# A change to a kernel

A Trainium2 kernel in Tile. Each change is traced through the code before it is run; then its result is given, and at the end why.

## The kernel

This version passes the check below. Parts that the changes do not touch are left out, as marked.

~~~python
import math
from contextlib import ExitStack
import numpy as np
import concourse.bass as bass
import concourse.bacc as bacc
import concourse.tile as tile
from concourse import mybir
from concourse.bass_utils import run_bass_kernel_spmd
from concourse.masks import make_identity
from concourse._compat import with_exitstack
F32 = mybir.dt.float32
I32 = mybir.dt.int32
U32 = mybir.dt.uint32
F32R = mybir.dt.float32r
BF16 = mybir.dt.bfloat16
AF = mybir.ActivationFunctionType
ALU = mybir.AluOpType
AX = mybir.AxisListType
PSUM = bass.MemoryType.PSUM
P = 128
T = 256
H = 16
D = 8
BT = 4
BLK = BT * P
E0, FF = 8, 512
E1 = 15
HID = 384
GRP = 4
EPS = 1e-5
NEG = -1e30
ROWS = ("b_v0", "b_c", "gamma", "beta", "b_v3", "b_proj", "b_router", "b_r2")
def head_of(m, j):
    return 8 * (m // 2) + 2 * j + m % 2
PERM = np.array([D * head_of(m, j) + d for m in range(4) for j in range(4) for d in range(D)])
def tables(nb):
# ... lines 37 to 46 left out
    which, sign = (p % D) % (D // 2), np.where(p % D < D // 2, f(1), f(-1))
    t["turn"] = (np.cos(ang2).astype(f)[:, which] + np.sin(ang2).astype(f)[:, which] * sign).T
    shift = np.stack([-((inner == 2 * m) | (inner == 2 * m + 1)).astype(f) for m in range(4)], 1)
    own = {"shift": np.repeat(shift[:, :, None], P, 2)}
# ... lines 51 to 59 left out
    own["fixed"] = np.broadcast_to(np.tile(fixed.reshape(1, 1, P), (1, 2, 1)), (P, 2, P))
# ... lines 61 to 63 left out
    t["place"] = p[:, None].astype(f)
    t["tiles"] = np.broadcast_to(np.arange(64, dtype=f), (P, 64))
    t["upper"] = (p[:, None] < p[None, :]).astype(f)
    t["pick8"] = np.broadcast_to(np.arange(E0, 0, -1, dtype=f), (P, E0))
    t["pick15"] = np.broadcast_to(np.arange(E1, 0, -1, dtype=f), (P, E1))
    at, n = {}, 0
    for k, v in t.items():
        at[k] = (n, n + v.shape[1])
        n += v.shape[1]
    return np.ascontiguousarray(np.concatenate(list(t.values()), 1), dtype=f), at, own
@with_exitstack
def four_layers(ctx: ExitStack, tc: tile.TileContext, a: dict, out: bass.AP, at: dict):
    nc = tc.nc
    V, S, G, PE = nc.vector, nc.scalar, nc.gpsimd, nc.tensor
    N = a["x"].shape[0]
    NT = N // P
    NBLK = N // BLK
    CAP = max(math.ceil(N * 2 * 1.25 / E0), 1)
    const = ctx.enter_context(tc.tile_pool(name="const", bufs=1))
    wts = ctx.enter_context(tc.tile_pool(name="wts", bufs=1))
    work = ctx.enter_context(tc.tile_pool(name="work", bufs=2))
    small = ctx.enter_context(tc.tile_pool(name="small", bufs=3))
    ps = ctx.enter_context(tc.tile_pool(name="ps", bufs=1, space=PSUM))
    dram = ctx.enter_context(tc.tile_pool(name="dram", bufs=2, space=bass.MemoryType.DRAM))
    def two_banks(name):
        return ps.tile([P, 2, BLK], F32, tag="s", bufs=3, name=name)
    def one_bank(name):
        return ps.tile([P, BLK], F32, tag="o", bufs=1, name=name)
    def av_bank(name):
        return ps.tile([P, BLK], F32, tag="av", bufs=1, name=name)
    xb = [const.tile([P, BT, P], F32, tag=f"x{i}", name=f"x{i}") for i in range(NBLK)]
    def load_x(i):
        nc.sync.dma_start(
            xb[i], a["x"][i * BLK : (i + 1) * BLK, :].rearrange("(t p) d -> p t d", p=P)
        )
    def load(name, shape=None, src=None, dtype=F32, tag=None):
        src = a[name] if src is None else src
        t = wts.tile(list(shape or src.shape), dtype, tag=tag or name, name=name)
        nc.sync.dma_start(t, src)
        return t
    for i in range(NBLK):
        load_x(i)
    tab = load("tables")
    def c(name):
        return tab[:, at[name][0] : at[name][1]]
    cols = load("cols")
    rows_w = a["rows"].shape[1]
    rows_t = load("rows", (P, rows_w), a["rows"].partition_broadcast(P))
    row = {}
    n = 0
# ... lines 114 to 128 left out
    ident = const.tile([P, P], F32, tag="ident", name="ident")
    make_identity(nc, ident)
    ones = const.tile([P, P], F32, tag="ones", name="ones")
    V.memset(ones, 1.0)
    vaug = []
    for i in range(2):
        t = const.tile([P, BT, H // 2, 48], F32, tag=f"vaug{i}", name=f"vaug{i}")
# ... lines 136 to 140 left out
    for i in range(2):
        t = const.tile([P, 2, P], F32, tag=f"maxs{i}", name=f"maxs{i}")
        nc.sync.dma_start(t, a["fixed"])
        maxs.append(t)
    def rounded(name):
        raw = work.tile(list(a[name].shape), F32, tag="e", bufs=4, name=f"{name}_raw")
        nc.sync.dma_start(raw, a[name])
        t = const.tile(list(a[name].shape), F32R, tag=name, name=name)
        G.tensor_copy(t, raw)
        return t
    shift, shift3, slopes = rounded("shift"), rounded("shift3"), rounded("slopes")
    half = {}
    for name in ("ident", "later", "laterT"):
        src = ident
        if name in a:
            src = work.tile([P, P], F32, tag="e", bufs=4, name=f"{name}_raw")
            nc.sync.dma_start(src, a[name])
        half[name] = const.tile([P, P], BF16, tag=f"{name}16", name=f"{name}16")
        G.tensor_copy(half[name], src)
    def inverse_root(var, n, name):
        def thin(tag, dtype=F32):
            return small.tile([P, n], dtype, tag=tag, bufs=2, name=f"{tag}_{name}")
# ... lines 163 to 166 left out
        for _ in range(3):
# ... lines 168 to 171 left out
        return y
    def normalize(srcs, dst_of, name):
        n = len(srcs) * BT
        mv = small.tile([P, n, 2], F32, tag="mv", name=f"mv_{name}")
        for i, src in enumerate(srcs):
            st = small.tile([P, BT, 6], F32, tag="bnst", name=f"bnst_{name}_{i}")
            for t in range(BT):
                V.bn_stats(st[:, t, :], src[:, t, :])
                V.bn_aggr(mv[:, i * BT + t, :], st[:, t, :])
        rs = inverse_root(mv[:, :, 1], n, name)
        for i, src in enumerate(srcs):
            dst = dst_of(i)
            for t in range(BT):
                k = i * BT + t
                V.tensor_scalar(
                    dst[:, t, :], src[:, t, :], mv[:, k, 0:1], rs[:, k : k + 1], ALU.subtract, ALU.mult
                )
    xn, xT = {}, {}
    def transposed(l, i):
        tr = one_bank(f"trx{l}_{i}_{nc.next_id()}")
        for t in range(BT):
            PE.transpose(tr[:, t * P : (t + 1) * P], xn[l, i][:, t, :], ident)
        tag, bufs = ("xT", 2) if l % 2 == 0 else ("xTo", 2)
        xT[l, i] = work.tile([P, BLK], F32, tag=tag, bufs=bufs, name=f"xT{l}_{i}_{nc.next_id()}")
        S.copy(xT[l, i], tr)
    def pre_norm(l, i):
        tag, bufs = ("xn", NBLK) if l < 3 else ("xno", 1)
        xn[l, i] = work.tile([P, BT, P], F32, tag=tag, bufs=bufs, name=f"xn{l}_{i}")
        normalize([xb[i]], lambda k: xn[l, i], f"{l}_{i}")
        transposed(l, i)
    def route(l, n, ne, k, logits, bias, pick, gates, chosen=None):
        nm = f"{l}_{n}_{nc.next_id()}"
        all_ = work.tile([P, 2, 2 * n * ne], F32, tag="e", bufs=4, name=f"all_{nm}") if l == 0 else None
        def wide(tag):
            if all_ is None:
                return small.tile([P, n, ne], F32, tag=tag, bufs=1, name=f"{tag}_{nm}")
            k = ("lg", "pr", "cur", "sel").index(tag)
            return all_.rearrange("p a (b n e) -> p (a b) n e", b=2, e=ne)[:, k]
        def thin(tag):
            return small.tile([P, n], F32, tag=tag, bufs=2, name=f"{tag}_{nm}")
        def over(x):
            return x.unsqueeze(2).to_broadcast([P, n, ne])
        def along(x):
            return x.unsqueeze(1).to_broadcast([P, n, ne])
        lg = wide("lg")
        if bias is None:
            V.tensor_copy(lg, logits)
        else:
            V.tensor_tensor(lg, logits, along(bias), ALU.add)
        mx = thin("mx")
        V.tensor_reduce(mx, lg, AX.X, ALU.max)
        V.tensor_tensor(lg, lg, over(mx), ALU.subtract)
        S.activation(lg, lg, AF.Exp)
        sm = thin("sm")
        V.tensor_reduce(sm, lg, AX.X, ALU.add)
# ... lines 227 to 231 left out
        for i in range(k):
            mx = thin("mx")
            V.tensor_reduce(mx, cur, AX.X, ALU.max)
            key = wide("lg")
            V.tensor_tensor(key, cur, over(mx), ALU.is_equal)
            V.tensor_tensor(key, key, along(pick), ALU.mult)
            mk = thin("mk")
            V.tensor_reduce(mk, key, AX.X, ALU.max)
            hot = wide("hot") if chosen is None else chosen[i]
            V.tensor_tensor(hot, key, over(mk), ALU.is_equal)
            if i < k - 1:
                nxt = wide("cur") if i == 0 else cur
# ... lines 244 to 251 left out
    def capacity(g):
        def wide(name):
            return work.tile([P, E0, NT], F32, tag="cap", bufs=3, name=name)
        def over(x):
            return x.unsqueeze(2).to_broadcast([P, E0, NT])
        def total(x, name):
            part = small.tile([P, E0], F32, tag="cap_part", name=f"part_{name}")
            V.tensor_reduce(part, x, AX.X, ALU.add)
            tot = one_bank(f"tot_{name}")
            PE.matmul(tot[:, :E0], ones, part, start=True, stop=True)
            return tot[:, :E0]
        thr = const.tile([P, E0], I32, tag="cap_thr", name="cap_thr")
        V.memset(thr, 0)
        cmp = wide("cap_cmp")
        for bit in range(29, -1, -1):
            cand = small.tile([P, E0], I32, tag="cap_cand", name=f"cand{bit}")
# ... lines 268 to 270 left out
            hit = small.tile([P, E0], I32, tag="cap_hit", name=f"hit{bit}")
# ... lines 272 to 275 left out
        above = wide("cap_above")
        V.tensor_tensor(above, g, tf, ALU.is_gt)
        V.tensor_tensor(cmp, g, tf, ALU.is_equal)
        room = const.tile([P, E0], F32, tag="cap_room", name="cap_room")
        V.tensor_scalar(room, total(above, "above"), -1.0, float(CAP), ALU.mult, ALU.add)
        run, _ = ranks(cmp, E0, NT, "cap")
# ... lines 282 to 285 left out
    def ranks(m, ne, n, name):
# ... lines 287 to 290 left out
        keep = work.tile([P, ne, n], F32, tag="pick", bufs=1, name=f"keep_{name}")
        V.memset(keep, 1.0)
        V.memset(keep[:, :, 0:1], 0.0)
        run = work.tile([P, ne, n], F32, tag="rank", bufs=1, name=f"rank_{name}")
        runf = run.rearrange("p e t -> p (e t)")
        V.tensor_tensor_scan(runf, keep.rearrange("p e t -> p (e t)"), sums[:, :w], 0.0, ALU.mult, ALU.add)
        counts = small.tile([P, ne], F32, tag="counts", bufs=2, name=f"counts_{name}")
# ... lines 298 to 303 left out
    def per_choice(hot, x, ne, n, name):
        t = work.tile([P, n, ne], F32, tag="pick", bufs=1, name=f"pick_{name}")
        V.tensor_tensor(t, hot, x.rearrange("p e t -> p t e"), ALU.mult)
        got = small.tile([P, n], F32, tag="picked", bufs=6, name=f"picked_{name}")
        V.tensor_reduce(got, t, AX.X, ALU.add)
        return got
    def indices(n, tag, name, bufs):
        return small.tile([P, n], U32, tag=tag, bufs=bufs, name=name)
    def scatter(rows, idx, l, blks, name):
        for n, i in enumerate(blks):
            for t in range(BT):
                k = n * BT + t
                yield 1.5
                x = G.indirect_dma_start(
                    out=rows[:, :], out_offset=bass.IndirectOffsetOnAxis(ap=idx[:, k : k + 1], axis=0),
                    in_=xn[l, i][:, t, :], in_offset=None, bounds_check=rows.shape[0] - 1, oob_is_err=False,
                )
                tc.add_to_no_dep_group(name, x.ins)
                tc.declare_no_dep(x.ins, group=name, reason="no row is written twice")
    def slots(name, rows, result, at_tile, w, nf, w1s, w2s, bias):
        one = len(w1s) == 1
        xs = work.tile([P, BT, P], F32, tag="xs", bufs=2, name=f"xs_{name}")
        view = lambda d: d[at_tile * P : (at_tile + w) * P, :].rearrange("(t p) d -> p t d", p=P)
        nc.sync.dma_start(xs[:, :w, :], view(rows))
        tr = one_bank(f"trs_{name}")
        for t in range(w):
            PE.transpose(tr[:, t * P : (t + 1) * P], xs[:, t, :], ident)
        xg = work.tile([P, BLK], F32, tag="xg", bufs=2, name=f"xg_{name}")
        S.copy(xg[:, : w * P], tr[:, : w * P])
        yield 0.2 * w
        if one:
            hs = []
            for f in range(0, nf, 2):
# ... lines 337 to 342 left out
                h = work.tile([P, 2, BLK], F32, tag="hT", bufs=3, name=f"h_{name}_{f}")
                S.activation(h[:, :, : w * P], ph[:, :, : w * P], AF.Relu)
                hs.append(h)
                yield 0.45 * w
            part = lambda t, f: hs[f // 2][:, f % 2, t * P : (t + 1) * P]
        else:
            ph = two_banks(f"ph_{name}")
            h = work.tile([P, 2, BLK], F32, tag="hT", bufs=3, name=f"h_{name}")
            at_ = lambda x, c: x[:, c // BT, c % BT * P : (c % BT + 1) * P]
            for t in range(w):
                for f in range(nf):
                    PE.matmul(
                        at_(ph, t * nf + f), w1s[t][:, f * P : (f + 1) * P], xg[:, t * P : (t + 1) * P],
                        start=True, stop=True,
                    )
            for t in range(w):
                for f in range(nf):
                    S.activation(at_(h, t * nf + f), at_(ph, t * nf + f), AF.Relu, bias=bias[t][:, f : f + 1])
            yield 0.25 * w * nf
            part = lambda t, f: at_(h, t * nf + f)
        po = one_bank(f"po_{name}")
        for t in range(w):
# ... lines 365 to 369 left out
        ys = work.tile([P, BT, P], F32, tag="ys", bufs=2, name=f"ys_{name}")
        S.copy(ys[:, :w, :].rearrange("p t d -> p (t d)"), po[:, : w * P])
        nc.sync.dma_start(view(result), ys[:, :w, :])
        yield 0.22 * w * nf
    def combine(i, result, choices, name):
        for t in range(BT):
            for k, (idx, gate) in enumerate(choices(t)):
                y = work.tile([P, P], F32, tag="yg", bufs=4, name=f"yg_{name}_{t}{k}")
                G.indirect_dma_start(
                    out=y, out_offset=None, in_=result[:, :],
                    in_offset=bass.IndirectOffsetOnAxis(ap=idx, axis=0),
                )
                V.scalar_tensor_tensor(xb[i][:, t, :], y, gate, xb[i][:, t, :], ALU.mult, ALU.add)
            yield 1.5
    def spread(l, i, src, name, inner):
        mem = dram.tile([P, 2, 2, BLK], F32, tag=name, name=f"{name}m_{l}_{i}")
        for rep in range(2):
            nc.sync.dma_start(mem[:, rep, :, :] if inner else mem[:, :, rep, :], src.bitcast(F32))
        return mem.rearrange("(m d) a b t -> (d a b) m t", m=4)
    def fetch(l, b, h):
        got = []
        for name, rows in zip("qk", qk[l, b // 2]):
            dst = work.tile([P, 2, T], F32R, tag=f"{name}x", bufs=5, name=f"{name}x_{l}_{b}{h}")
            at_ = b % 2 * T
            nc.sync.dma_start(dst.bitcast(F32), rows[:, 2 * h : 2 * h + 2, at_ : at_ + T])
            got.append(dst)
        fetched[l, b, h] = got
        yield 0
    def halves(l, i, s):
        return work.tile([P, 2, BLK], F32R, tag="half", bufs=1, name=f"half{s}_{l}_{i}")
    def queries_keys(l, i):
        got = []
        for s in range(2):
            x = halves(l, i, s)
            if l == 0:
                parts = []
                pqs = two_banks(f"pq{s}_{l}_{i}")
                for k, ang in enumerate(("cos", "sin")):
                    pq = pqs[:, k, :]
                    PE.matmul(
                        pq, wa0[:, (2 * s + k) * P : (2 * s + k + 1) * P], xT[l, i], start=True, stop=True
                    )
                    u = work.tile([P, BLK], F32, tag="blk", bufs=4, name=f"rope{s}{k}_{i}")
                    V.scalar_tensor_tensor(
                        u.rearrange("p (b t) -> p b t", t=T),
                        pq.rearrange("p (b t) -> p b t", t=T),
                        cols[:, 2 * s + k : 2 * s + k + 1],
                        c(ang).unsqueeze(1).to_broadcast([P, BLK // T, T]),
                        ALU.add,
# ... lines 419 to 422 left out
                f = work.tile([P, BLK], F32, tag="blk", bufs=4, name=f"rope2{s}_{i}")
                G.tensor_tensor(f, parts[0], parts[1], ALU.add)
                S.copy(x[:, 0, :], f)
                G.tensor_tensor(x[:, 1, :], f, x[:, 0, :].bitcast(F32), ALU.subtract)
            else:
                w = wa2 if l == 2 else wa3
                pq = one_bank(f"pq{s}_{l}_{i}")
                PE.matmul(pq, w[:, s * P : (s + 1) * P], xT[l, i], start=True, stop=True)
                for b in range(BLK // T):
                    k = slice(b * T, (b + 1) * T)
                    if l == 2:
                        turn = c("turn")[:, i * (BLK // T) + b : i * (BLK // T) + b + 1]
                        S.activation(x[:, 0, k], pq[:, k], AF.Copy, scale=turn)
                        V.scalar_tensor_tensor(
                            x[:, 1, k], pq[:, k], turn, x[:, 0, k].bitcast(F32), ALU.mult, ALU.subtract
                        )
                if l == 3:
# ... lines 440 to 443 left out
                    )
            got.append(spread(l, i, x, "qk"[s], s == 1))
            yield 2
        qk[l, i] = got
    def values(l, i):
        w = {0: wa0[:, 4 * P : 5 * P], 2: wa2[:, 2 * P : 3 * P], 3: wa3[:, 2 * P : 3 * P]}[l]
        pv = one_bank(f"pv{l}_{i}")
        for t in range(BT):
            PE.matmul(pv[:, t * P : (t + 1) * P], xT[l, i][:, t * P : (t + 1) * P], w, start=True, stop=True)
        va = vaug[i % 2]
        for k in range(2):
            src = pv.rearrange("p (t h k d) -> p t h k d", t=BT, k=2, d=D)[:, :, :, k, :]
            dst = va[:, :, :, 32 * k : 32 * k + D]
            if l == 2:
                V.tensor_copy(dst, src)
            else:
                b = row[f"b_v{l}"].rearrange("p (h k d) -> p h k d", k=2, d=D)[:, :, k, :]
                V.tensor_tensor(dst, src, b.unsqueeze(1).to_broadcast([P, BT, H // 2, D]), ALU.add)
        vals[l, i] = va
        yield 2
    scale = 1.0 / math.sqrt(D)
    def hide_later(s, which):
        PE.matmul(
            s.rearrange("p (g k) -> p g k", g=2)[:, :, 0:P],
            half["ident"], half[which].unsqueeze(1).to_broadcast([P, 2, P]), start=False, stop=True,
        )
    qk, vals, fetched, tops, products = {}, {}, {}, {}, {}
    def strip(j):
        return slice(32 * j, 32 * j + 32)
    def front(l, b, h):
# ... lines 474 to 476 left out
        if h == 0:
            tops[l, b] = small.tile([P, 4, 4, 2], F32, tag="mraw", bufs=2, name=f"mraw_{nm}")
        mraw = tops[l, b]
        for g in range(2):
            m = 2 * h + g
            s1 = [two_banks(f"s1_{nm}_{m}{u}") for u in range(2)]
            for q in range(2):
                for j in range(4):
                    lo = q * P if causal else q * T
                    w = P if causal and q == 0 else T
                    PE.matmul(
                        s1[j // 2][:, j % 2, lo : lo + w], qx[strip(j), g, q * P : (q + 1) * P],
                        kx[strip(j), g, :w], start=not causal or q == 0, stop=not causal,
                    )
            if causal:
# ... lines 492 to 499 left out
            for u in range(2):
                to = mraw[:, m, 2 * u : 2 * u + 2, :]
                if causal:
                    for q, (lo, hi) in enumerate(((0, P), (P, P + T))):
                        V.tensor_reduce(to[:, :, q], s1[u][:, :, lo:hi], AX.X, ALU.max)
                else:
                    V.tensor_reduce(to, s1[u].rearrange("p j (q k) -> p j q k", q=2), AX.X, ALU.max)
            yield 2.5
        if h == 0:
# ... lines 509 to 512 left out
        for q in range(2):
            V.tensor_copy(parts[:, q, :, 0:8:2].bitcast(F32R), raw[:, q])
            V.tensor_tensor(parts[:, q, :, 1:8:2], raw[:, q], parts[:, q, :, 0:8:2], ALU.subtract)
        tr = one_bank(f"trm_{nm}")
        for q in range(2):
            PE.transpose(tr[:, q * P : (q + 1) * P], mx[:, q, :], ident)
        top = tops[l, b] = work.tile([P, T], F32R, tag="top", name=f"top_{nm}")
        S.copy(top, tr[:, :T])
        yield 1
    def back(l, b, h):
# ... lines 523 to 532 left out
        def times_values(m):
            half, slot = divmod(m, 2)
            for k in range(2):
                w0 = P if causal and k else 0
                for j in range(4):
                    PE.matmul(
                        av[32 * j : 32 * j + 32, half * T + w0 : (half + 1) * T],
                        va[:, 2 * bb + k, 4 * half + j, 16 * slot : 16 * slot + 32],
                        es[m][j // 2][:, j % 2, k * T : k * T + T - w0],
                        start=k == 0 and slot == 0, stop=k == 1 and slot == 1,
                    )
        for g in range(2):
            m = 2 * h + g
            s2 = [two_banks(f"s2_{nm}_{m}{u}") for u in range(2)]
            for k in range(2):
                lo, hi = k * T, w if k else T
                for j in range(4):
                    PE.matmul(
                        s2[j // 2][:, j % 2, lo:hi], kx[strip(j), g, k * P : (k + 1) * P],
                        qx[strip(j), g, T - (hi - lo) : T], start=k == 0, stop=False,
                    )
            if causal:
                for k in range(2):
                    lo, hi = k * T, w if k else T
                    for j in range(4):
                        PE.matmul(
                            s2[j // 2][:, j % 2, lo:hi], shift3[strip(j), m, k * P : (k + 1) * P],
                            top[strip(j), T - (hi - lo) :], start=False, stop=False,
                        )
                for j in range(4):
                    hide_later(s2[j // 2][:, j % 2, :], "laterT")
            else:
                for j in range(4):
                    PE.matmul(
                        s2[j // 2][:, j % 2, :].rearrange("p (k q) -> p k q", k=2), shift[strip(j), m, :],
                        top[strip(j), :].unsqueeze(1).to_broadcast([32, 2, T]), start=False, stop=True,
                    )
            es[m] = []
            for u in range(2):
                e = work.tile([P, 2, 2 * T], F32, tag="e", bufs=4, name=f"e_{nm}_{m}{u}")
                S.activation(e[:, :, :w], s2[u][:, :, :w], AF.Exp, scale=scale)
                es[m].append(e)
            yield 2
            if g:
                times_values(m - 1)
                yield 0.5
        times_values(2 * h + 1)
        yield 0.5
        if h == 0:
            return
        avs = work.tile([P, 2 * T], F32, tag="avs", bufs=1, name=f"avs_{nm}")
        S.copy(avs, av)
        tr = av_bank(f"tra_{nm}")
        for half in range(2):
            for q in range(2):
                PE.transpose(
                    tr[:, (2 * q + half) * P : (2 * q + half + 1) * P],
                    avs[:, half * T + q * P : half * T + (q + 1) * P], ident,
                )
        t4 = tr.rearrange("p (g s r) -> p g s r", s=2, r=16)
        rc = small.tile([P, 16, 2, 1], F32, tag="rc", name=f"rc_{nm}")
        V.reciprocal(rc, t4[:, :, :, D : D + 1])
        y = work.tile([P, 2, P], F32, tag="y", name=f"y_{nm}")
        V.tensor_tensor(
            y.rearrange("p q (g s d) -> p (q g) s d", s=2, d=D), t4[:, :, :, 0:D],
            rc.to_broadcast([P, 16, 2, D]), ALU.mult,
        )
        xs = xb[i][:, 2 * bb : 2 * bb + 2, :]
        if not causal:
            V.tensor_tensor(xs, xs, y, ALU.add)
        else:
            tr = av_bank(f"try_{nm}")
            for q in range(2):
                PE.transpose(tr[:, q * P : (q + 1) * P], y[:, q, :], ident)
            yT = work.tile([P, T], F32, tag="yT", bufs=1, name=f"yT_{nm}")
            S.copy(yT, tr[:, :T])
            po = av_bank(f"poy_{nm}")
            for q in range(2):
# ... lines 611 to 613 left out
    def hide_later(s, which):
        PE.matmul(
            s.rearrange("p (g k) -> p g k", g=2)[:, :, 0:P],
            half["ident"], half[which].unsqueeze(1).to_broadcast([P, 2, P]), start=False, stop=True,
        )
    def logits_of(l, i, w, ne, po, at_tile):
        for t in range(BT):
            k = at_tile + t
            PE.matmul(po[:, k * ne : (k + 1) * ne], xT[l, i][:, t * P : (t + 1) * P], w, start=True, stop=True)
    def gates_T(l, i, g, ne):
        tr = one_bank(f"trg{l}_{i}")
        for t in range(BT):
            PE.transpose(tr[:ne, t * P : (t + 1) * P], g[:, t, :], ident)
        gT = work.tile([ne, BLK], F32, tag="gT", bufs=1, name=f"gT{l}_{i}")
        V.tensor_copy(gT, tr[:ne, :])
        return gT
    def add_rows(i, po):
        xf = xb[i].rearrange("p t d -> p (t d)")
        V.tensor_tensor(xf, xf, po, ALU.add)
    g0 = const.tile([P, E0, NT], F32, tag="g0", name="g0")
    chosen0 = [const.tile([P, NT, E0], BF16, tag=f"chosen{k}", name=f"chosen{k}") for k in range(2)]
    nothing = work.tile([P, P], F32, tag="ys", bufs=2, name="nothing")
    V.memset(nothing, 0.0)
    def empty(rows):
        n = rows.shape[0] // P
        nc.sync.dma_start(
            rows.rearrange("(t p) d -> p t d", p=P), nothing.unsqueeze(1).to_broadcast([P, n, P])
        )
    rows0 = dram.tile([E0 * CAP, P], F32, tag="rows0", bufs=1, name="rows0")
    result0 = dram.tile([E0 * CAP, P], F32, tag="result0", bufs=1, name="result0")
    empty(rows0)
    SORTED = {1: (E1, 3, 1), 2: (E0, 1, FF // P)}
    tiles, rows, results = {}, {}, {}
    for l, (ne, nk, _) in SORTED.items():
        tiles[l] = (GRP * BLK * nk - ne) // P + ne
        for g in range(NBLK // GRP):
            shape = [tiles[l] * P, P]
            rows[l, g] = dram.tile(shape, F32, tag=f"rows{l}{g}", bufs=1, name=f"rows{l}{g}")
            results[l, g] = dram.tile(shape, F32, tag=f"result{l}{g}", bufs=1, name=f"result{l}{g}")
            empty(rows[l, g])
    def route_0():
        lgs = work.tile([P, NT, E0], F32, tag="pick", bufs=1, name="lg0")
        for i in range(NBLK):
            pre_norm(0, i)
            lg = one_bank(f"lg0_{i}")
            logits_of(0, i, wr0, E0, lg, 0)
            V.tensor_copy(
                lgs[:, i * BT : (i + 1) * BT, :], lg[:, : BT * E0].rearrange("p (t e) -> p t e", e=E0)
            )
        route(
            0, NT, E0, 2, lgs, None, c("pick8"),
            g0.rearrange("p e t -> p t e"), chosen0,
        )
    taken0 = []
    def sort_0():
        yield from capacity(g0)
        m = work.tile([P, E0, NT], F32, tag="cap", bufs=3, name="kept0")
        V.tensor_scalar(m, g0, 0.0, None, ALU.is_gt)
        slot, _ = ranks(m, E0, NT, "l0")
# ... lines 673 to 675 left out
        for k in range(2):
            at_ = per_choice(chosen0[k], slot, E0, NT, f"slot{k}")
            kept = per_choice(chosen0[k], m, E0, NT, f"kept{k}")
            gate = small.tile([P, NT], F32, tag=f"gate{k}", bufs=1, name=f"gate{k}")
            V.tensor_copy(gate, per_choice(chosen0[k], g0, E0, NT, f"gate{k}"))
            V.tensor_tensor(at_, at_, kept, ALU.mult)
            back = indices(NT, f"back{k}", f"back{k}", 1)
            V.tensor_copy(back, at_)
            V.tensor_scalar(kept, kept, -float(E0 * CAP), float(E0 * CAP), ALU.mult, ALU.add)
            idx = indices(NT, f"to{k}", f"to{k}", 1)
            V.tensor_tensor(idx, at_, kept, ALU.add)
            to.append(idx)
            taken0.append((back, gate))
        yield 1
        for i in range(NBLK):
            for k in range(2):
                yield from scatter(rows0, to[k][:, i * BT : (i + 1) * BT], 0, [i], "to0")
    def expert_weights(name):
        return work.tile([P, 2 * FF + FF // P], F32, tag="we", bufs=3, name=name)
    def ffn_0():
        per = CAP // P
        for e in range(E0):
            w = expert_weights(f"we0_{e}")
            nc.sync.dma_start(w[:, : 2 * FF], a["experts_0"][e * P : (e + 1) * P, :])
            for t in range(0, per, BT):
                yield from slots(
                    f"0_{e}_{t}", rows0, result0, e * per + t, min(BT, per - t),
                    FF // P, [w[:, 0:FF]], [w[:, FF : 2 * FF]], None,
                )
    def combine_0(i):
        yield from combine(
            i, result0,
            lambda t: [(b[:, i * BT + t : i * BT + t + 1], g[:, i * BT + t : i * BT + t + 1]) for b, g in taken0],
            f"0_{i}",
        )
    lam = const.tile([P, 3], F32, tag="lam", name="lam")
    S.activation(lam[:, 0:1], cols[:, 6:7], AF.Exp, scale=-1.0)
    V.tensor_scalar(lam[:, 0:1], lam[:, 0:1], 1.0, None, ALU.add)
    V.reciprocal(lam[:, 0:1], lam[:, 0:1])
    V.tensor_scalar(lam[:, 1:2], lam[:, 0:1], -1.0, 1.0, ALU.mult, ALU.add)
    V.tensor_tensor(lam[:, 2:3], lam[:, 1:2], cols[:, 7:8], ALU.mult)
    gates, chosen, backs, ks, whose = {}, {}, {}, {}, {}
    def new_group(l, g):
        ne, nk, _ = SORTED[l]
        n = GRP * BT
        gates[l, g] = small.tile([P, n, ne], F32, tag=f"gates{l}", bufs=2, name=f"gates{l}_{g}")
        chosen[l, g] = [
            small.tile([P, n, ne], BF16, tag=f"hot{l}{k}", bufs=2, name=f"hot{l}{k}_{g}") for k in range(nk)
        ]
    def recurrence(i):
        pre_norm(1, i)
        lg = one_bank(f"lg1_{i}")
        logits_of(1, i, wr1, E1, lg, 0)
        at_ = i % GRP * BT
        if at_ == 0:
            new_group(1, i // GRP)
        own = gates[1, i // GRP][:, at_ : at_ + BT, :]
        route(
            1, BT, E1, 3, lg[:, : BT * E1].rearrange("p (t e) -> p t e", e=E1), row["b_router"],
            c("pick15"), own, [hot[:, at_ : at_ + BT, :] for hot in chosen[1, i // GRP]],
        )
        yield 3
        pb = one_bank(f"pb_{i}")
        PE.matmul(pb, wbc[:, 0:P], xT[1, i], start=True, stop=True)
        v = work.tile([P, BLK], F32, tag="blk", bufs=4, name=f"v1_{i}")
        S.activation(v, pb, AF.Identity, bias=lam[:, 2:3], scale=lam[:, 1:2])
        h = work.tile([P, BLK], F32, tag="blk", bufs=4, name=f"h1_{i}")
        for b in range(BLK // T):
# ... lines 744 to 752 left out
        z = work.tile([P, BT, P], F32, tag="blk", bufs=4, name=f"z_{i}")
        V.tensor_tensor(z, xn[1, i], po.rearrange("p (t d) -> p t d", t=BT), ALU.add)
        G.tensor_tensor(z, z, row["b_c"].unsqueeze(1).to_broadcast([P, BT, P]), ALU.add)
        yield 2
        normalize([z], lambda k: z, f"z_{i}")
        G.tensor_tensor(z, z, row["gamma"].unsqueeze(1).to_broadcast([P, BT, P]), ALU.mult)
        G.tensor_tensor(z, z, row["beta"].unsqueeze(1).to_broadcast([P, BT, P]), ALU.add)
        G.tensor_tensor(xb[i], xb[i], z, ALU.add)
        yield 1
    def shared_1(i):
        cw = small.tile([P, BT, E1 + 1], F32, tag="cw", bufs=2, name=f"cw_{i}")
# ... lines 764 to 768 left out
        h = work.tile([P, BLK], F32, tag="blk", bufs=4, name=f"h1s_{i}")
        S.activation(h, ph, AF.Relu, bias=cols[:, 8:9])
# ... lines 771 to 778 left out
    def prepare_2(k):
# ... lines 780 to 784 left out
        at_ = k % GRP * BT
# ... lines 786 to 788 left out
        route(
            2, BT, E0, 1, lg[:, : BT * E0].rearrange("p (t e) -> p t e", e=E0), row["b_r2"],
            c("pick8"), g, [hot[:, at_ : at_ + BT, :] for hot in chosen[2, k // GRP]],
        )
        yield 2
# ... lines 794 to 800 left out
    def sort(l, g):
        ne, nk, _ = SORTED[l]
# ... lines 803 to 805 left out
        m = work.tile([P, ne, n], F32, tag="cap", bufs=3, name=f"m_{nm}")
        flip = lambda x: x.rearrange("p t e -> p e t")
        V.tensor_copy(m, flip(hots[0]))
        for hot in hots[1:]:
            V.tensor_tensor(m, m, flip(hot), ALU.add)
        slot, counts = ranks(m, ne, n, nm)
        def per_expert(tag, dtype=F32):
            return small.tile([P, ne], dtype, tag=tag, bufs=2, name=f"{tag}_{nm}")
# ... lines 814 to 821 left out
        yield 2
        backs[l, g], ks[l, g] = [], []
        for k, hot in enumerate(hots):
            back = indices(n, f"back{l}{k}", f"back{k}_{nm}", 2)
            V.tensor_copy(back, per_choice(hot, slot, ne, n, f"s{k}_{nm}"))
            gate = small.tile([P, n], F32, tag=f"gate{l}{k}", bufs=2, name=f"gate{k}_{nm}")
            V.tensor_copy(gate, per_choice(hot, flip(gates[l, g]), ne, n, f"g{k}_{nm}"))
            backs[l, g].append(back)
            ks[l, g].append((back, gate))
        nt = tiles[l]
        past = work.tile([P, nt, ne], BF16, tag="pick", bufs=1, name=f"past_{nm}")
        V.tensor_tensor(
            past, c("tiles")[:, :nt].unsqueeze(2).to_broadcast([P, nt, ne]),
            ends.unsqueeze(1).to_broadcast([P, nt, ne]), ALU.is_ge,
        )
        of = small.tile([P, nt], F32, tag=f"of{l}", bufs=1, name=f"of_{nm}")
        V.tensor_reduce(of, past, AX.X, ALU.add)
        V.tensor_scalar(of, of, float(ne - 1), float(P), ALU.min, ALU.mult)
        whose[l, g] = indices(nt, f"whose{l}", f"whose_{nm}", 2)
        V.tensor_scalar(whose[l, g], of, c("place"), None, ALU.add)
        yield 2
        for j in range(GRP):
            for back in backs[l, g]:
                yield from scatter(
                    rows[l, g], back[:, j * BT : (j + 1) * BT], l, [g * GRP + j], f"to{l}{g}"
                )
    def sorted_experts(l, g):
        _, _, nf = SORTED[l]
# ... lines 850 to 853 left out
        for j in range(0, tiles[l], at_once):
            n = min(at_once, tiles[l] - j)
            ws = []
            for k in range(n):
# ... lines 858 to 867 left out
            yield from slots(
                f"{l}_{g}_{j}", rows[l, g], results[l, g], j, n, nf, [w[:, 0:each] for w in ws],
                [w[:, each : 2 * each] for w in ws], [w[:, 2 * each :] for w in ws],
            )
    def combine_sorted(l, i):
        g, at_ = i // GRP, i % GRP * BT
        yield from combine(
            i, results[l, g],
            lambda t: [(b[:, at_ + t : at_ + t + 1], w[:, at_ + t : at_ + t + 1]) for b, w in ks[l, g]],
            f"{l}_{i}",
        )
    w3 = {}
    def weights_3():
        w3[0] = wts.tile([P, 3, HID], F32, tag="w3", name="w3")
        for k in range(3):
            raw = work.tile([P, HID], I32, tag="blk", bufs=4, name=f"w3i{k}")
            nc.sync.dma_start(raw, a["ffn_3"][:, k * HID : (k + 1) * HID])
            V.tensor_scalar(w3[0][:, k, :], raw, float(np.float32(1.0 / 127.0)), None, ALU.mult)
    nh = HID // P
    def prepare_3(k):
        pre_norm(3, k)
        yield 2
        yield from queries_keys(3, k)
    def ffn_3(i):
        hs = wts.tile([P, nh, BLK], F32, tag="h3", name=f"h3_{i}")
        for f in range(nh):
            s = slice(f * P, (f + 1) * P)
            pp = two_banks(f"pp_{i}_{f}")
            pg, pu = pp[:, 0, :], pp[:, 1, :]
            PE.matmul(pg, w3[0][:, 0, s], xT[3, i], start=True, stop=True)
            PE.matmul(pu, w3[0][:, 1, s], xT[3, i], start=True, stop=True)
            t = work.tile([P, BLK], F32, tag="blk", bufs=4, name=f"t3_{i}_{f}")
            S.activation(t, pg, AF.Tanh, scale=0.5)
            V.scalar_tensor_tensor(t, t, 1.0, pg, ALU.add, ALU.mult)
            V.tensor_tensor(hs[:, f, :], pu, t, ALU.mult)
# ... lines 903 to 910 left out
        yield 2
    done = set()
    def prepare_0(k):
        transposed(0, k)
        yield 1
        yield from queries_keys(0, k)
    def values_of(l, k):
        yield from values(l, k)
        if l == 3:
            G.tensor_tensor(
                xb[k], xb[k], row["b_proj"].unsqueeze(1).to_broadcast([P, BT, P]), ALU.add
            )
    def finish(k):
        nc.sync.dma_start(
            out[k * BLK : (k + 1) * BLK, :].rearrange("(t p) d -> p t d", p=P), xb[k]
        )
        yield 0
    def weights():
        weights_3()
        yield 0
    blocks = range(NBLK)
    of = lambda g: range(g * GRP, (g + 1) * GRP)
    lanes_of = {}
    def task(lane, name, steps, *needs):
        lanes_of.setdefault(lane, []).append((name, steps, [n for n in needs if n]))
    heads = [(l, b) for l in (0, 2, 3) for b in range(N // T)]
    attended = lambda l, k: [("back", l, 2 * k, 1), ("back", l, 2 * k + 1, 1)]
    whole = lambda l, k: attended(l, k) + [("combine", l, k)]
    for n, (l, b) in enumerate(heads):
        k = b // 2
        for h in range(2):
            old = 2 * n + h - 5
            freed = ("back", *heads[old // 2], old % 2) if old >= 0 else None
            task("fetch", ("fetch", l, b, h), fetch(l, b, h), ("qk", l, k), freed)
            task(
                "front", ("front", l, b, h), front(l, b, h), ("fetch", l, b, h),
                ("back", *heads[n - 2], 1) if n >= 2 else None,
            )
            task("back", ("back", l, b, h), back(l, b, h), ("front", l, b, 1), ("values", l, k))
        if b % 2 == 0:
            task(
                "values", ("values", l, k), values_of(l, k), ("qk", l, k),
                ("back", *heads[n - 3], 1) if n >= 4 else None,
            )
            then = [("fetch", *heads[n - 3], 1), ("values", heads[n - 4][0], heads[n - 4][1] // 2)] if n >= 4 else []
            if l == 0:
                task("prep", ("qk", 0, k), prepare_0(k), *then)
            elif l == 2:
                task("prep2", ("qk", 2, k), prepare_2(k), ("combine", 1, k), ("shared", 1, k), ("sort", 1, k // GRP), *then)
            else:
                task(
                    "prep3", ("qk", 3, k), prepare_3(k), *whole(2, k), ("weights", 3, 0), *then,
                    ("feed", 3, k - 2) if k > 1 else ("shared", 1, NBLK - 1),
                )
    for k in blocks:
        task("prep", ("recur", 1, k), recurrence(k), *whole(0, k), ("shared", 1, k - 2) if k > 1 else None)
        task("shared", ("shared", 1, k), shared_1(k), ("recur", 1, k))
        task("feed3", ("feed", 3, k), ffn_3(k), ("qk", 3, k))
        task("feed3", ("finish", 3, k), finish(k), *attended(3, k))
    task("feed", ("sort", 0, 0), sort_0(), ("route", 0, 0))
    task("feed", ("feed", 0, 0), ffn_0())
    for k in blocks:
        task("feed", ("combine", 0, k), combine_0(k))
    for l in (1, 2):
        for g in range(NBLK // GRP):
            name = ("recur", 1) if l == 1 else ("qk", 2)
            task("sort", ("sort", l, g), sort(l, g), *[(*name, k) for k in of(g)])
            task("feed", ("feed", l, g), sorted_experts(l, g), ("sort", l, g))
            for k in of(g):
                task("feed", ("combine", l, k), combine_sorted(l, k))
    task("prep3", ("weights", 3, 0), weights(), ("shared", 1, 0))
    lanes_of["prep3"].insert(0, lanes_of["prep3"].pop())
    route_0()
    done.add(("route", 0, 0))
    lanes = [[0.0, lane] for lane in lanes_of.values()]
    while any(lane for _, lane in lanes):
        ready = [x for x in lanes if x[1] and all(d in done for d in x[1][0][2])]
        assert ready, [x[1][0] for x in lanes if x[1]]
        now = min(x[0] for x in ready)
        for x in lanes:
            if x not in ready:
                x[0] = max(x[0], now)
        x = min(ready, key=lambda x: x[0])
        name, steps, _ = x[1][0]
        try:
            x[0] += next(steps)
        except StopIteration:
            done.add(name)
            x[1].pop(0)
def expert_rows(w1, w2, b1=None):
    e, d, f = w1.shape
    got = [w1, w2.reshape(e, f // P, P, d).transpose(0, 2, 1, 3).reshape(e, P, f)]
    if b1 is not None:
        got.append(b1.reshape(e, f // P, P).transpose(0, 2, 1))
    return np.concatenate(got, 2).reshape(e * P, -1)
def layout(i):
    cat, asc = np.concatenate, np.ascontiguousarray
    nb = i["L0_attn_x"].shape[0]
    swap = np.arange(P) ^ 1
    w, b = i["L0_attn_W_qkv"], i["L0_attn_b_qkv"]
    q, k, v = w[:P][PERM], w[P : 2 * P][PERM], w[2 * P :]
    bq, bk, bv = b[:P][PERM], b[P : 2 * P][PERM], b[2 * P :]
    w3, b3 = i["L3_attn_W_attn"], i["L3_attn_b_attn"]
    a = {
        "x": i["L0_attn_x"].reshape(nb * T, P),
        "tables": tables(nb)[0],
        **tables(nb)[2],
        "cols": np.stack(
            [bq, bq[swap], bk, bk[swap], b3[:P][PERM], b3[P : 2 * P][PERM], i["L1_attn_log_lambda_raw"],
             i["L1_attn_bb"], i["L1_ffn_sb1"]], 1,
        ),
        "rows": cat(
            [bv, i["L1_attn_bc"], i["L1_attn_gamma"], i["L1_attn_beta"], b3[2 * P :], i["L3_attn_b_proj"],
             i["L1_ffn_router_b"], i["L2_ffn_br"]]
# ... lines 1025 to 1045 left out
def kernel(**inputs):
# ... lines 1047 to 1050 left out
    for name, x in layout(inputs).items():
        arrays[f"in_{name}"] = x
        args[name] = nc.dram_tensor(f"in_{name}", x.shape, mybir.dt.from_np(x.dtype), kind="ExternalInput").ap()
    out = nc.dram_tensor("out_0", (shape[0] * T, P), F32, kind="ExternalOutput").ap()
# ... lines 1055 to 1059 left out
~~~

## The check

Each version is built for the chip and then run in the instruction-level simulator with its race detector on. The run must end, and the outputs must be finite and agree with the reference within bounds. A version can fail by a data race, a semaphore race, a deadlock, NaN or inf, wrong values, a read of memory that it has not written, or a refusal by the build. The simulator fills memory that was never written with NaN and refuses most reads of bytes that still belong to an earlier tile. Tile gives a tile its slot at its first write; tiles of one tag take their slots in the order in which the code first writes them, while other ready work may be reordered; a deadlock over slots is found when the kernel is built.

## Change 1, to the kernel above

~~~diff
--- before.py
+++ after.py
@@ -85,6 +85,14 @@
     small = ctx.enter_context(tc.tile_pool(name="small", bufs=3))
     ps = ctx.enter_context(tc.tile_pool(name="ps", bufs=1, space=PSUM))
     dram = ctx.enter_context(tc.tile_pool(name="dram", bufs=2, space=bass.MemoryType.DRAM))
+    last = {}
+    def in_turn(tag, x):
+        if tag in last:
+            tc.add_manual_dep(
+                x.ins, last[tag].ins.name,
+                mybir.DependencyInfo(mybir.DependencyClass.NoSync, mybir.DependencyReason.DATA), reason="in turn",
+            )
+        last[tag] = x
     def two_banks(name):
         return ps.tile([P, 2, BLK], F32, tag="s", bufs=3, name=name)
     def one_bank(name):
@@ -193,7 +201,7 @@
             PE.transpose(tr[:, t * P : (t + 1) * P], xn[l, i][:, t, :], ident)
         tag, bufs = ("xT", 2) if l % 2 == 0 else ("xTo", 2)
         xT[l, i] = work.tile([P, BLK], F32, tag=tag, bufs=bufs, name=f"xT{l}_{i}_{nc.next_id()}")
-        S.copy(xT[l, i], tr)
+        in_turn(tag, S.copy(xT[l, i], tr))
     def pre_norm(l, i):
         tag, bufs = ("xn", NBLK) if l < 3 else ("xno", 1)
         xn[l, i] = work.tile([P, BT, P], F32, tag=tag, bufs=bufs, name=f"xn{l}_{i}")
@@ -391,7 +399,7 @@
         for name, rows in zip("qk", qk[l, b // 2]):
             dst = work.tile([P, 2, T], F32R, tag=f"{name}x", bufs=5, name=f"{name}x_{l}_{b}{h}")
             at_ = b % 2 * T
-            nc.sync.dma_start(dst.bitcast(F32), rows[:, 2 * h : 2 * h + 2, at_ : at_ + T])
+            in_turn("fetch", nc.sync.dma_start(dst.bitcast(F32), rows[:, 2 * h : 2 * h + 2, at_ : at_ + T]))
             got.append(dst)
         fetched[l, b, h] = got
         yield 0
@@ -570,7 +578,7 @@
             es[m] = []
             for u in range(2):
                 e = work.tile([P, 2, 2 * T], F32, tag="e", bufs=4, name=f"e_{nm}_{m}{u}")
-                S.activation(e[:, :, :w], s2[u][:, :, :w], AF.Exp, scale=scale)
+                in_turn("e", S.activation(e[:, :, :w], s2[u][:, :, :w], AF.Exp, scale=scale))
                 es[m].append(e)
             yield 2
             if g:
@@ -982,21 +990,31 @@
     lanes_of["prep3"].insert(0, lanes_of["prep3"].pop())
     route_0()
     done.add(("route", 0, 0))
-    lanes = [[0.0, lane] for lane in lanes_of.values()]
-    while any(lane for _, lane in lanes):
-        ready = [x for x in lanes if x[1] and all(d in done for d in x[1][0][2])]
-        assert ready, [x[1][0] for x in lanes if x[1]]
-        now = min(x[0] for x in ready)
-        for x in lanes:
-            if x not in ready:
-                x[0] = max(x[0], now)
-        x = min(ready, key=lambda x: x[0])
-        name, steps, _ = x[1][0]
-        try:
-            x[0] += next(steps)
-        except StopIteration:
-            done.add(name)
-            x[1].pop(0)
+    tasks = {name: steps for lane in lanes_of.values() for name, steps, _ in lane}
+    order = []
+    G0, G1 = of(0), of(1)
+    def attend(l, ks):
+        got = []
+        for k in ks:
+            got += [("qk", l, k), ("values", l, k)]
+            for b in (2 * k, 2 * k + 1):
+                for h in range(2):
+                    got += [("fetch", l, b, h), ("front", l, b, h)]
+                for h in range(2):
+                    got += [("back", l, b, h)]
+        return got
+    order += [("sort", 0, 0)] + attend(0, G0) + [("feed", 0, 0)] + [("combine", 0, k) for k in blocks]
+    rec = lambda ks, g: [x for k in ks for x in (("recur", 1, k), ("shared", 1, k))] + [("sort", 1, g), ("feed", 1, g)] + [("combine", 1, k) for k in ks]
+    f2 = lambda ks, g: [("sort", 2, g), ("feed", 2, g)] + [("combine", 2, k) for k in ks]
+    order += rec(G0, 0) + attend(0, G1) + attend(2, G0) + f2(G0, 0) + rec(G1, 1) + attend(2, G1) + f2(G1, 1)
+    order += [("weights", 3, 0)]
+    for k in blocks:
+        order += attend(3, [k]) + [("feed", 3, k), ("finish", 3, k)]
+    assert len(set(order)) == len(order)
+    for n in order:
+        for _ in tasks.pop(n):
+            pass
+    assert not tasks, list(tasks)
 def expert_rows(w1, w2, b1=None):
     e, d, f = w1.shape
     got = [w1, w2.reshape(e, f // P, P, d).transpose(0, 2, 1, 3).reshape(e, P, f)]
~~~

### Trace

1. The hunks in order.
 (a) A dict `last` and `in_turn(tag, x)`, which adds a NoSync edge through `tc.add_manual_dep`.
 (b) The ScalarE copy PSUM tag "o" → `xT[l, i]` is wrapped under key "xT" or "xTo" (2 slots each).
 (c) The `nc.sync` loads into tags "qx" and "kx" (5 slots each) are wrapped under "fetch".
 (d) The ScalarE Exp into tag "e" (4 slots) is wrapped under "e".
 (e) The lane loop with its `needs` is removed. `order` is a fixed list, and each generator is drained whole. No shape, bank or tile size changes.

2. Edge direction. The call is `add_manual_dep(x.ins, last[tag].ins.name, ...)`, with x the newer instruction. Could the edge run backwards, so that the older waits on the newer? The API's first argument is the instruction edges go *from*, and `issue_after` is described as adding an edge "to `ins` from each instruction" that must come behind it. So from = the dependent, to = the earlier one. Exp 2 depends on Exp 1, and Exp 3 on Exp 2. All edges point back in code order, as tile dependencies do, so no cycle forms.

3. Is NoSync enough? It gives no wait, only queue order. The keys hold one engine each: "xT"/"xTo" are always `S.copy`, "e" always `S.activation`, and "fetch" always `nc.sync`. The Trainium skill says that ScalarE's queue is strict FIFO. For the DMAs, issue order is not completion order, but nobody takes the edge as completion: `qx` and `kx` are separate tiles and their readers keep Tile's own waits.

4. Could the manual edge replace a real synchronising edge between the same two instructions? Successive "e" tiles are different tiles among 4 slots, successive xT tiles alternate over 2, and the q and k loads write different tags. The next q load goes to another of 5 slots. Neighbours in a chain share no bytes, so no needed wait lies on exactly that pair. `x.ins` is already used on the indirect DMA's result; `.ins.name` is the form the API names.

5. Names in `order`. `of(1)` is range(4, 8), so the list suits NBLK = 8. The input size is in lines left out; tags such as `gates{l}` with 2 buffers fit two groups but do not prove it. With NBLK = 8, `heads` has 16 b per layer. `attend` for k=0 gives qk, values, then for b=0: fetch/front h0, fetch/front h1, back h0, back h1, then b=1. For k=7 it ends at b=15. Layers 0 and 2 get G0 and G1, and layer 3 each k. Sort and feed exist for (0,0), (1,0), (1,1), (2,0), (2,1). Combine appears for l=0 over `blocks`, for l=1 in `rec`, for l=2 in `f2`. Recur, shared, feed 3, finish and weights are each there once. Both asserts close.

6. The removed needs, replayed. `fetch(l,b,h)` reads `qk[l, b//2]`, set by the qk task just before. `front` follows its fetch. `back` needs `("front", l, b, 1)`, and both fronts precede both backs. `values` precedes back. `recur 1,k` needs attention 0 and combine 0: for k=0..3 both have run; for k=4..7 `attend(0, G1)` comes before `rec(G1, 1)`. `qk 2,k` needs combine 1, shared 1 and sort 1 of its group: `rec(G0,0)` precedes `attend(2,G0)`, and `rec(G1,1)` precedes `attend(2,G1)`. `qk 3,k` needs layer 2 whole, shared 1,7 and weights: all are earlier.

7. Combine 0 now updates `xb[4..7]` before their layer-0 attention. Does that attention read a changed input? `prepare_0` calls `transposed(0, k)`, which reads `xn[0,k]`, made in `route_0`, not `xb`. `back` adds `xs + y`. Only the order of two float adds changes, which is well inside rounding.

8. The xn ring is the tightest item: tag "xn", 8 slots. `route_0` fills 0..7 with xn[0,0..7]. `rec(G0)` takes slots 0..3; xn[0,0..3] were last read by the scatter and `attend(0,G0)`, both earlier. `attend(0,G1)` reads xn[0,4..7], still in slots 4..7. If `prepare_2` (left out in part) allocates through `pre_norm`, `attend(2,G0)` takes four free slots next: xn[1,0..3] ended in `sort(1,0)` and xn[0,4..7] in `attend(0,G1)`. `f2(G0,0)` scatters xn[2,0..3]. `rec(G1,1)` takes the other four of these. `attend(2,G1)` takes four freed by `sort(2,0)`.

9. xT. Each `prepare_0` transposes afresh and `values` follows at once: one live tile of 2. For "xTo", xT[1,i] serves recurrence and shared before the next i; xT[3,k] lives through the block's attention until `ffn_3(k)`, and nothing allocates "xTo" between. `vaug[k % 2]` is a persistent tile: values k+2 comes after all backs of k in code, so Tile orders the overwrite.

10. Slot cycles. "e": one back makes 2 tiles for g=0 and 2 for g=1, then `times_values(m-1)` reads the first pair and `times_values(2*h+1)` the second. That is 4 live of 4, and the next h begins with all reads already written in the code. "qx"/"kx": 2 live of 5. "q"/"k" in DRAM: one block live. "s": a pair of 3. "av": one bank carried from back h0 to back h1, nothing between takes it. "hT": 2 of 3. "blk", "pick", "cap": a drained generator leaves no other lane's tiles open. Every slot a tile needs is freed by earlier code, so the earliest unissued instruction can always proceed, and the new back-pointing edges keep that true.

11. Group state. `gates{l}` and `hot{l}{k}` hold two groups with 2 buffers; group 1 evicts nothing. `back{l}{k}`, `gate{l}{k}` and `whose{l}` likewise. `rows[l,g]` and `results[l,g]` are separate DRAM tiles; `empty` precedes the scatters, and feed and combine follow them. `w3` and `h3` may share slots with early weights (load lines left out), but they are first written after all work of layers 0, 1 and 2 in code.

12. Layer 3, k=0 and k=7: qk, values with the `b_proj` add, fronts, backs, `ffn_3(k)`, then `finish(k)` stores `xb[k]` last. Nothing writes `xb[k]` later.

13. Weighing. No race, stale read or cycle follows from the printed lines. The remaining risks are the unseen block count and hidden tile sharing in `prepare_2` or `shared_1`. The riskiest access is the read of `xn[0,4..7]` in `attend(0, G1)` after `rec(G0, 0)` has taken four slots of the ring; it closes with `tag, bufs = ("xn", NBLK)`. The forecast is a pass.

Verdict before the run: it passes the check (chance of passing: 82 in 100).

### Result

The version passed the check.

## Why change 1 passed

A near version deadlocked:

~~~text
DeadlockException: Deadlock detected!
Tile xT3_2_15711_15712 (needed by I-15713, InstTensorCopy from kernel.py::204) is waiting for a slot of tag 'xTo' of pool 'work' (bufs=2); all of that tag's slots are held by xT3_0_14461_14462, xT3_1_15086_15087.
Tile xn3_4_17069 (needed by I-17099, InstTensorScalarPtr from kernel.py::194) is waiting for a slot of tag 'xno' of pool 'work' (bufs=1); all of that tag's slots are held by xn3_3_16296.
Tile mv_3_7_18945 (needed by I-18948, InstBNStatsAggregate from kernel.py::188) is waiting for a slot of tag 'mv' of pool 'small' (bufs=3); all of that tag's slots are held by mv_3_4_17070, mv_3_5_17695, mv_3_6_18320.
[cut]
~~~

From that version to this one:

~~~diff
--- before.py
+++ after.py
@@ -1009,6 +1009,6 @@
     order += rec(G0, 0) + attend(0, G1) + attend(2, G0) + f2(G0, 0) + rec(G1, 1) + attend(2, G1) + f2(G1, 1)
     order += [("weights", 3, 0)]
-    for g in (G0, G1):
-        order += attend(3, g) + [("feed", 3, k) for k in g] + [("finish", 3, k) for k in g]
+    for k in blocks:
+        order += attend(3, [k]) + [("feed", 3, k), ("finish", 3, k)]
     assert len(set(order)) == len(order)
     for n in order:
~~~

The tightest place is tag "xTo" in layer 3. `transposed` makes one `xT[3, k]` per block with `bufs=2`, and the last reader of each is `ffn_3(k)`, through `PE.matmul(pg, w3[0][:, 0, s], xT[3, i], ...)` and its pair for `pu`.

The near version wrote `attend(3, g)` for a whole group before any `("feed", 3, k)`. So `xT3_0` and `xT3_1` still had readers to come later in the code when the copy for `xT3_2` asked for a third slot. The message says just that: `xT3_2_15711_15712` waits on tag 'xTo', held by `xT3_0_14461_14462` and `xT3_1_15086_15087`. The waits on 'xno' and 'mv' likely follow from it.

The passing lines, `for k in blocks: order += attend(3, [k]) + [("feed", 3, k), ("finish", 3, k)]`, put `ffn_3(k)` straight after block k's attention. One layer-3 `xT` is then live at a time, and block 2 finds a slot whose readers are all earlier code. The lane loop had the same protection in the need `("feed", 3, k - 2) if k > 1`. The deciding rule, a slot is free only after its tile's last access (here the reads of `xT[3, i]` in `ffn_3`), fits the message. The `in_turn` edges point from newer to older instructions, so they add no backward wait.

On a chip. No chip run of this version is shown, and a pass in the simulator leaves that open.

The trace in hindsight. The forecast was right. Step 9 decided it: xT[3,k] lives until `ffn_3(k)` "and nothing allocates "xTo" between". Step 13 ranked the `xn` ring as riskiest instead of this tag.

False words in step 6: "`qk 3,k` needs layer 2 whole, shared 1,7 and weights". The code asks for shared 1,7 only for k = 0 and 1; for k > 1 the need is `("feed", 3, k - 2)`, the one guarding "xTo". The step also leaves out other slot needs, such as `*then` and the `("back", *heads[n - 2], 1)` of `front`. The order satisfies them all, so the step's conclusion holds. 

The pass settles the block count of step 5, since both asserts held, and the edge direction of step 2. Steps 8 and 11 rested partly on left-out lines, those of `prepare_2` and of the weight loads.

To carry over. When a dependency-driven task order is replaced by a fixed list, take each tag's `bufs` and count the tiles whose last access still lies ahead in the list at each new first write; check the removed needs that served only to free slots, such as `("feed", 3, k - 2)`.
